# A change to a kernel

A Trainium2 kernel in raw Bass. Each change is traced through the code before it is run; then its result is given, and at the end why.

## The inputs

From the reference program:

~~~python
kernel_name = 'mk_audio_tower_d1_tok_audfeat256_r4_a49ae5'
~~~

The reference program's inputs, by name, type and shape:

~~~text
x: float32 [32, 4, 250]
L0_tok_W1: float32 [64, 4]
L0_tok_b1: float32 [64]
L0_tok_W2: float32 [64, 64]
L0_tok_b2: float32 [64]
L0_tok_W3: float32 [64, 4]
L0_tok_b3: float32 [64]
L0_tok_W4: float32 [64, 64]
L0_tok_b4: float32 [64]
L0_attn_e: float32 [4, 512, 64]
L0_attn_p: float32 [512, 64]
L0_attn_ln_scale: float32 [64]
L0_attn_W_q: float32 [8, 64, 64]
L0_attn_W_k: float32 [8, 64, 64]
L0_attn_W_v: float32 [8, 64, 64]
L0_attn_W_o: float32 [64, 512]
L0_attn_gamma: float32 [1, 8, 1, 1]
L0_ffn_gate_w: float32 [64, 16]
L0_ffn_gate_b: float32 [16]
L0_ffn_w1: float32 [16, 64, 128]
L0_ffn_b1: float32 [16, 128]
L0_ffn_w2: float32 [16, 128, 64]
L0_ffn_b2: float32 [16, 64]
L0_ffn_gamma: float32 [64]
L0_ffn_beta: float32 [64]
~~~

## The kernel

This version passes the check below. Parts that the changes do not touch are left out, as marked.

~~~python
from contextlib import ExitStack
import numpy as np
import concourse.bass as bass
from concourse import mybir
ALU = mybir.AluOpType
ACT = mybir.ActivationFunctionType
AX = mybir.AxisListType
F32 = mybir.dt.float32
F32R = mybir.dt.float32r
BF16 = mybir.dt.bfloat16
ds = bass.ds
B, D_IN, L = 32, 4, 250
D = 64
H = 8
E = 16
F = 128
G = 16
R = 128 // E
STEPS = 8
T = L // 2
PAIRS = B // 2
C = 2 * L
CH = 4
NCHUNK = PAIRS * CH
LANES = 4
ROUNDS = 2
LP = PAIRS // (ROUNDS * LANES)
EPS = 1e-5
BIG = 3.0e38
PARTS = 3
XROWS = PARTS * PARTS * D_IN
AROWS = XROWS + PARTS
HALF = 64
XK = HALF + AROWS
ONES2 = 1.0019378662109375
Q_ROW, ONE_ROW, K_ROW, S_ROWS = 64, 80, 96, 112
C_IDENT = 0
C_W1, C_W2, C_MS1, C_MS2 = 128, 129, 130, 131
C_IND = 132
C_II = C_IND + H
C_COLS = C_II + D
def constants():
# ... lines 43 to 53 left out
    c[:, C_II:C_II + D] = np.tile(np.eye(D), (2, 1))
# ... lines 55 to 58 left out
def build(nc, cst, xin, xparts, acws, w24, wqT, wkT, wvT, woT, wq, wk, gam, lns,
          gw, gb, w1, b1, w2, b2, fg, fb, out):
    with ExitStack() as ctx:
        def sb(name, shape, dt=F32):
            return ctx.enter_context(nc.sbuf_tensor(name, shape, dt))
        def sem(name):
            return ctx.enter_context(nc.semaphore(name))
        def f32(ap):
            return ap.bitcast(F32)
        bank = [ctx.enter_context(nc.psum_tensor(f"bank{i}", [128, 512], F32)) for i in range(8)]
# ... lines 69 to 72 left out
        gam_sb, lns_sb = sb("gam_sb", [128, H]), sb("lns_sb", [T, D])
        gw_sb, gb_sb = sb("gw_sb", [D, E]), sb("gb_sb", [T, E])
        b1_sb, nb1 = sb("b1_sb", [128, G]), sb("nb1", [128, G])
        w1_sb, w2_sb = sb("w1_sb", [128, G, 128]), sb("w2_sb", [128, G, D])
# ... lines 77 to 96 left out
        qkw = sb("qkw", [T, CH, S_ROWS])
        lg = sb("lg", [T, 8, CH, E])
        top = sb("top", [T, 12, CH])
        desc = sb("desc", [T, E])
        wtok = sb("wtok", [T, CH, E, R])
# ... lines 102 to 106 left out
        def phase(*tensors):
            with ExitStack() as scope:
                return [[scope.enter_context(nc.sbuf_tensor(f"{name}{j}", shape, dt)) for j in range(n)]
                        for name, n, shape, dt in tensors]
# ... lines 111 to 153 left out
        b_y, b_f, b_half, b_res = sem("b_y"), sem("b_f"), sem("b_half"), sem("b_res")
        c_ln, c_hn, c_xt, c_s1, c_lg, c_gate, c_e, c_wt, c_wbs = (
            sem(n) for n in ("c_ln", "c_hn", "c_xt", "c_s1", "c_lg", "c_gate", "c_e", "c_wt", "c_wbs"))
        c_up, c_relu, c_gated, c_gatep, c_dn = (sem(n) for n in ("c_up", "c_relu", "c_gated", "c_gatep", "c_dn"))
        c_inv, c_yz, c_yl, c_yh, c_y, c_f, c_yt, c_fin, c_gres, c_pout, c_out, c_half = (
            sem(n) for n in ("c_inv", "c_yz", "c_yl", "c_yh", "c_y", "c_f", "c_yt", "c_fin", "c_gres", "c_pout", "c_out", "c_half"))
        def full(t):
            return t[tuple(slice(None) for _ in t.shape)]
        def gate_count(p, n):
            first = min(n, 13) + max(0, n - 16)
            return n if p == 0 else GATE + (p - 1) * (GATE - 3) + first
        def wait(eng, s, value):
            if not (isinstance(value, int) and value <= 0):
                eng.wait_ge(s, value)
        W_LOADS = [(wqv_sb[0:64, :, :], wqT), (wko_sb[0:64, :, :], wkT),
                   (wqv_sb[64:128, :, :], wvT), (wko_sb[64:128, :, :], woT)]
        S_LOADS = [(c_sb, cst), (acws_sb, acws)]
        A_LOADS = [(w24_sb, w24), (gam_sb, gam)]
        B_LOADS = [(wraw[:, 0, :], wq), (wraw[:, 1, :], wk), (lns_sb, lns), (gw_sb, gw), (gb_sb, gb),
                   (w1_sb, w1), (b1_sb, b1), (w2_sb, w2), (b2raw, b2), (fg_sb, fg), (fb_sb, fb)]
        def steps(step, first):
            for p in range(first, PAIRS + 2):
                step(p, p % 2, 0 <= p - 2, 0 <= p - 1 < PAIRS, p < PAIRS, p + 1 < PAIRS)
        def first_step(p):
            return p == 1
        def lane_step(t):
            return t % LANES, t // LANES
        def units_at(t):
            return [(k, s) for k, (at, s) in enumerate(FIRST_UNITS) if at == t]
        def lane_out(j):
            return bank[2 * j + 1][0:T, :].rearrange("p (c a d) -> p a c d", c=CH, a=2)
        def tokens_a(j, i):
            return h_all[:, 2 * LANES * CH * i:2 * LANES * CH * (i + 1), :]\
                .rearrange("p (a k c) d -> p a k c d", a=2, k=LANES)[:, :, j, :, :]
        def is_g(k):
            return k >= 8 and k % 2 == 0
        def score_bank(n):
            return bank[(6, 5, 7)[n % 3]]
        def unit_bank(k):
            return bank[2 + UNIT_BANKS[UNIT_ORDER.index(k)]]
        def ev_count(p, k):
            return 16 * p + (k if p == 0 else UNIT_ORDER.index(k)) + 1
        def units(v):
            return UNIT_ORDER[slice(0, 0) if v == 0 else slice(3 * (v - 1), 3 * v) if v < 3 else slice(2 * v, 2 * v + 2)]
        def valid(q):
            return 0 <= q < PAIRS
        def wait_read(eng, q, g):
            n_act = sum(k <= g for k in ACT_GROUPS)
            if g in ACT_GROUPS:
                wait(eng, c_relu, len(ACT_GROUPS) * q + n_act)
            else:
                wait(eng, c_gated, (G - len(ACT_GROUPS)) * q + g + 1 - n_act)
        def wait_gated(eng, q, g):
            if g in ACT_GROUPS:
                wait(eng, c_gatep, len(ACT_GROUPS) * q + sum(k <= g for k in ACT_GROUPS))
            else:
                wait_read(eng, q, g)
        def up_bank(g):
            return bank[4 + g % 4]
        def replicate(eng, dst, half, rev, p0, n, s, d0):
            cols = slice(p0 * C, (p0 + n) * C)
            src = xparts[rev, :, :].rearrange("p (d c) -> (p d) c", d=D_IN)[:, cols]
            eng.dma_start(dst[half:half + XROWS, d0 * C:(d0 + n) * C],
                          src.unsqueeze(1).to_broadcast([PARTS * D_IN, PARTS, n * C])).then_inc(s, 16)
        def replicas(eng, i, halves):
            for half in halves:
                replicate(eng, xa, half, 1 if half else 0, 2 * LANES * i, 2 * LANES, a_xa[i], 2 * LANES * i)
            for half in halves:
                replicate(eng, xw, half, 0 if half else 1, 2 * LANES * i + LANES, LANES, a_xw[i], LANES * i)
        def wait_scratch(eng):
            eng.wait_ge(a_scr, 16 * PARTS)
            eng.wait_ge(s_prepg, PREP_GX)
            eng.wait_ge(a_ones, 1)
        def spread_count(p):
            return 32 + 64 * p
        def wait_spread(eng, p, u):
            if u >= 2:
                eng.wait_ge(b_dup[u - 2], spread_count(p))
            elif p > 1:
                eng.wait_ge(b_dup[u + 2], spread_count(p - 1))
        def wait_low(eng, p, u):
            if u >= 2:
                eng.wait_ge(b_low[u - 2], 32 * p)
            elif p > 1:
                eng.wait_ge(b_low[u + 2], 32 * (p - 1))
        block = ctx.enter_context(nc.Block())
        @block.sync
        def _(sp):
# ... lines 242 to 247 left out
            for i in range(ROUNDS):
                replicas(sp, i, (0, HALF) if i else (0,))
                if i == 0:
                    for dst, src in B_LOADS:
                        sp.dma_start(full(dst), full(src)).then_inc(ld_b, 16)
            def spread(p, j, u):
                sp.wait_ge(b_ev, ev_count(p, 8 + 2 * u))
                wait(sp, b_sc, 16 * (p - 1))
                for a in range(2):
                    for rows in (slice(0, 64), slice(64, 128)):
                        sp.dma_start(f32(m1[j][rows, 2 * u + a, :]), f32(mtop[u % 2][64 * a:64 * a + 64, :]))\
                            .then_inc(b_dup[u], 16)
                sp.wait_ge(b_gl, 4 * p + u + 1)
                for a in range(2):
                    sp.dma_start(f32(m2[j][0:64, 2 * u + a, :]), f32(mlow[u % 2][64 * a:64 * a + 64, :]))\
                        .then_inc(b_low[u], 16)
            def duplicate(p, j, u):
                if p > 0:
                    spread(p, j, u)
                    return
                sp.wait_ge(b_ev, 16 * p + 9 + 2 * u)
                for a in range(2):
                    sp.dma_start(f32(m1[j][64 - 64 * a:128 - 64 * a, 2 * u + a, :]),
                                 f32(m1[j][64 * a:64 * a + 64, 2 * u + a, :])).then_inc(b_dup[u], 16)
            def step_b(p, j, old2, old, new, ln):
                if new:
                    duplicate(p, j, 0)
                    duplicate(p, j, 1)
                    sp.wait_ge(b_s2, p + 1)
                    wait(sp, b_sc, 16 * (p - 1))
                    for k in range(2):
                        sp.dma_start(f32(m2[j][ONE_ROW + k:ONE_ROW + k + 1, :, :]),
                                     f32(s2[j][Q_ROW + k * H:Q_ROW + (k + 1) * H, :])).then_inc(b_row, 16)
                    duplicate(p, j, 2)
                    duplicate(p, j, 3)
            steps(step_b, 0)
            for i in range(PAIRS):
                if i < PAIRS - 1:
                    sp.wait_ge(c_pout, i + 1)
                else:
                    sp.wait_ge(c_last, 1)
                src = res if i < PAIRS - 1 else res_last
                sp.dma_start(out[ds(i * 2, 2), :, :].rearrange("b (k t) d -> t (b k) d", k=2), src[:, :, :])\
                    .then_inc(c_out, 16)
            sp.wait_ge(c_out, 16 * PAIRS)
        @block.gpsimd
        def _(gp):
            count = [0]
            def done(ins):
                count[0] += 1
                ins.then_inc(s_prepg, 1)
                gp.wait_ge(s_prepg, count[0])
# ... lines 300 to 316 left out
            done(gp.memset(qkw[:, :, ONE_ROW:ONE_ROW + 2], 1.0))
            done(gp.iota(lg[:, 7, 0, :].bitcast(mybir.dt.int32), [[-1, E]], base=E, channel_multiplier=0))
            done(gp.tensor_copy(desc[:, :], lg[:, 7, 0, :].bitcast(mybir.dt.int32)))
            gp.wait_ge(ld_s, 16 * len(S_LOADS))
            gp.wait_ge(ld_b, 16 * len(B_LOADS))
            for j in range(2):
                done(gp.tensor_copy(m2[j][K_ROW:S_ROWS, :, :],
                                    c_sb[K_ROW:S_ROWS, C_IND:C_IND + H].unsqueeze(2).to_broadcast([2 * H, H, C])))
            gp.wait_ge(s_prep, PREP_W)
            for q, src in ((0, 0), (1, 1), (2, 3)):
                done(gp.tensor_copy(wqku_hi[:, q, :], wraw[:, src, :]))
            done(gp.tensor_copy(wg_hi[:, :], wraw[:, 2, :]))
            for q, src in ((0, 0), (1, 1), (2, 3)):
                done(gp.tensor_tensor(wqku_lo[:, q, :], wraw[:, src, :], f32(wqku_hi[:, q, :]), ALU.subtract))
            done(gp.tensor_tensor(wg_lo[:, :], wraw[:, 2, :], f32(wg_hi[:, :]), ALU.subtract))
            done(gp.tensor_scalar(nb1[:, :], b1_sb[:, :], -1.0, None, ALU.mult))
            done(gp.tensor_copy(b1m[:, :], b1_sb[:, :]))
            for g in ACT_GROUPS:
                done(gp.memset(b1m[:, g:g + 1], 0.0))
            done(gp.tensor_tensor(b2p[:, :, :], w2_sb[:, :, :], b1m[:, :].unsqueeze(2).to_broadcast([128, G, D]), ALU.mult))
            for n in (8, 4, 2, 1):
                done(gp.tensor_tensor(b2p[:, 0:n, :], b2p[:, 0:n, :], b2p[:, n:2 * n, :], ALU.add))
            done(gp.tensor_scalar(b2f[:, :], b2raw[:, :], 1.0 / R, None, ALU.mult))
            done(gp.tensor_tensor(b2f[:, :], b2f[:, :], b2p[:, 0, :], ALU.add))
            assert count[0] == PREP_G
            lns4 = lns_sb[:, :].unsqueeze(1).unsqueeze(1).to_broadcast([T, CH, 2, D])
            gneg4 = gneg[0:T, :].unsqueeze(1).unsqueeze(1).to_broadcast([T, CH, 2, H])
            def wide(t):
                return t.unsqueeze(2).to_broadcast([T, CH, D])
            def centred(p, s_out):
                gp.tensor_tensor(hc[:, :, :], h_all[:, ds(p * CH, CH), :], wide(aggr[:, :, 0]), ALU.subtract)\
                    .then_inc(s_out, 1)
            def b_scales(p):
# ... lines 350 to 365 left out
            def b_tokens(p):
                gp.wait_ge(b_inv, 7 * p + 7)
                centred(p, b_hc)
                gp.wait_ge(b_hc, p + 1)
                gp.tensor_tensor(z[:, :, :], hc[:, :, :], wide(inv[:, 6, :]), ALU.mult).then_inc(b_z, 1)
                gp.wait_ge(b_z, p + 1)
                wait(gp, b_xt, p)
                gp.tensor_tensor(xn[:, :, :, :], z[:, :, :].unsqueeze(2).to_broadcast([T, CH, 2, D]),
                                 lns4, ALU.mult).then_inc(b_xn, 1)
            def step_b(p, j, old2, old, new, ln):
# ... lines 376 to 380 left out
                if new:
# ... lines 382 to 389 left out
                    gp.tensor_tensor(
                        qkw[:, :, Q_ROW:Q_ROW + 2 * H].rearrange("p c (a h) -> p c a h", a=2),
                        qk[:, :, 0, :].unsqueeze(2).to_broadcast([T, CH, 2, H]), gneg4, ALU.mult).then_inc(b_qkw, 1)
                    gp.tensor_tensor(
                        qkw[:, :, K_ROW:K_ROW + 2 * H].rearrange("p c (a h) -> p c a h", a=2),
                        qk[:, :, 1, :].unsqueeze(2).to_broadcast([T, CH, 2, H]), gneg4, ALU.mult).then_inc(b_qkw, 1)
                if ln:
                    if p == 0:
# ... lines 398 to 418 left out
            def gate_group(q, g):
                n = len(ACT_GROUPS) * q + ACT_GROUPS.index(g)
                gp.wait_ge(c_relu, n + 1)
                gp.wait_ge(c_wbs, q + 1)
                wait(gp, c_dn, 8 * q + g // 2 - 3)
                gp.tensor_tensor(gated[g % 8][:, :], relu_sb[n % 3][:, :], wb[q % 2][:, :], ALU.mult).then_inc(c_gatep, 1)
            def c_total(q):
                gp.wait_ge(c_yl, q + 1)
                gp.wait_ge(c_yh, q + 1)
                wait(gp, c_f, q)
                gp.tensor_tensor(y_moe[:, :], y_low[:, :], y_high[:, :], ALU.add).then_inc(c_y, 1)
            def c_result(q, n):
                if n == 0:
                    gp.wait_ge(c_yz, q + 1)
                    gp.tensor_tensor(yz[:, 1, :, :], yz[:, 0, :, :], fg_sb[:, :].unsqueeze(1).to_broadcast([T, CH, D]),
                                     ALU.mult).then_inc(c_gres, 1)
                else:
                    gp.wait_ge(c_gres, 2 * q + 1)
                    gp.tensor_tensor(yz[:, 2, :, :], yz[:, 1, :, :], fb_sb[:, :].unsqueeze(1).to_broadcast([T, CH, D]),
                                     ALU.add).then_inc(c_gres, 1)
                    gp.wait_ge(c_gres, 2 * q + 2)
# ... lines 440 to 442 left out
            def step_c(p):
                if p < PAIRS + 2:
                    c_scales(p + 1)
                if p == PAIRS:
                    gp.wait_ge(b_res, PAIRS)
                    gp.tensor_tensor(h_fb[:, :, :], h_all[:, (PAIRS - 1) * CH:PAIRS * CH, :],
                                     fb_sb[:, :].unsqueeze(1).to_broadcast([T, CH, D]), ALU.add).then_inc(c_hfb, 1)
                for n, g in enumerate(ACT_GROUPS):
                    if valid(p - 1):
# ... lines 452 to 461 left out
        def _(act):
            for dst, src in S_LOADS:
                act.dma_start(full(dst), full(src)).then_inc(ld_s, 16)
            for dst, src in W_LOADS:
                act.dma_start(full(dst), full(src)).then_inc(ld_w, 16)
            for dst, src in A_LOADS:
                act.dma_start(full(dst), full(src)).then_inc(ld_a, 16)
            act.wait_ge(a_table, 1)
            act.activation(spare2[:, :], spare[:, :], ACT.Relu)
            wait_scratch(act)
            replicas(act, 0, (HALF,))
            def evac(j, i, k):
                act.wait_ge(a_mm[j], i * STEPS + k + 1)
                ps = bank[2 * j][:, 0:C].rearrange("p (b l) -> p b l", b=2)
                if k < STEPS - 1:
                    act.activation(st_a[j][:, :, 1:L + 1], ps, ACT.Relu).then_inc(a_sa[j], 1)
                else:
                    wait(act, a_c[j], i)
                    act.activation(sh0[j][0:64, :, 1:L], ps[0:64, :, 0:L - 1], ACT.Relu)
                    act.activation(sh1[j][64:128, :, 0:L - 1], ps[64:128, :, L - 2::-1], ACT.Relu)\
                        .then_inc(a_sa[j], 1)
# ... lines 483 to 497 left out
            def round_b(p, j):
                act.wait_ge(b_xt, p + 1)
                wait(act, b_s1, p)
                act.activation(rnd1[:, :], bank[0][:, 0:C], ACT.Copy).then_inc(b_rnd, 1)
                wait(act, b_sc, 16 * (p - 1))
                act.activation(s2[j][0:64, :], bank[0][0:64, 0:C], ACT.Copy).then_inc(b_rnd, 1)
            def round_rows(p):
                act.wait_ge(b_qt, p + 1)
                wait(act, b_s2, p)
                act.activation(rnd2[64:S_ROWS, :], bank[0][64:S_ROWS, 0:C], ACT.Copy).then_inc(b_rnd2, 1)
            def unit(p, j, k, src):
                act.wait_ge(b_pj, ev_count(p, k))
                if is_g(k) and p > 0:
                    u = (k - 8) // 2
                    wait_spread(act, p, u)
                    act.wait_ge(b_gl, 4 * p + u - 1)
                    act.activation(mtop[u % 2][:, :], src[:, 0:C], ACT.Copy).then_inc(b_ev, 1)
                elif is_g(k):
                    for a in range(2):
                        last = act.activation(m1[j][64 * a:64 * a + 64, k - 8 + a, :],
                                              src[64 * a:64 * a + 64, 0:C], ACT.Copy)
                    last.then_inc(b_ev, 1)
                elif k < 8:
                    wait(act, b_sum, 8 * p + k - 1)
                    act.activation(sq[k % 2][:, :, :], src[0:T, :].rearrange("p (h d) -> p h d", h=H), ACT.Square)\
                        .then_inc(b_ev, 1)
                else:
                    wait(act, b_pv, 8 * (p - 1))
                    act.activation(u_sb[j][:, (k - 8) // 2, :], src[0:T, :], ACT.Copy).then_inc(b_ev, 1)
            def first_pair(t):
                if t == FIRST_TOKENS:
                    act.wait_ge(s_prepg, PREP_G)
                    act.wait_ge(b_xt, 1)
                    act.activation(rnd1[:, :], bank[0][:, 0:C], ACT.Copy).then_inc(b_rnd, 1)
                    act.wait_ge(b_rnd, 1)
                    act.activation(s2[0][0:64, :], f32(rnd1[0:64, :]), ACT.Copy).then_inc(b_rnd, 1)
                for k, s in units_at(t):
                    unit(0, 0, k, bank[2 * lane_step(s)[0]])
                if t == FIRST_ROWS:
                    round_rows(0)
# ... lines 538 to 540 left out
            def evac_y(p, b):
                act.wait_ge(b_pv, 8 * p + 4 * b + 4)
                wait(act, b_f, p)
                act.activation(y_att[b][:, :], bank[1][:, 0:L], ACT.Copy).then_inc(b_y, 1)
            def step_b(p, j, old2, old, new, ln):
                def exps(v, c):
                    n = 2 * v + c
                    n += 16 * (p - 1)
                    act.wait_ge(b_sc, n + 1)
                    wait(act, b_pv, 8 * (p - 1) + v + 1 - PROBS)
                    act.activation(prob[(8 * (p - 1) + v) % PROBS][:, :, c, :], score_bank(n)[0:T, 0:C].rearrange("p (h l) -> p h l", h=2),
                                   ACT.Exp).then_inc(b_exp, 1)
# ... lines 553 to 572 left out
            def start_c(v):
                if v == 0:
                    normed(0)
                if v == 1:
                    tokens_c(0)
                if v == 5:
                    gate_weights(0)
                if v == 6:
                    normed(1)
                if v == 7:
                    tokens_c(1)
                    token_weights(0)
            def step_b_tail(p, j, old2, old, new, ln):
                if p == PAIRS + 1:
                    evac_y(p - 2, 1)
                else:
                    step_b(p, j, old2, old, new, ln)
            def tokens_c(q):
                act.wait_ge(c_xt, q + 1)
                if q < 2:
                    act.wait_ge(b_dup[q + 2], spread_count(PAIRS - 1))
                act.activation(cs1[q % 3][:, :], bank[2][:, 0:C], ACT.Copy).then_inc(c_s1, 1)
            def normed(q):
                act.wait_ge(c_inv, 3 * q + 3)
                wait(act, c_xt, q)
                wait(act, c_half, q - 3)
                for c in range(CH):
                    last = act.activation(cxn[q % 4][:, c, :, :], h_all[:, q * CH + c, :].unsqueeze(1).to_broadcast([T, 2, D]),
                                          ACT.Identity, bias=cnb[:, 0, c:c + 1], scale=cinv[:, 0, c:c + 1])
                last.then_inc(c_hn, 1)
            def result(q):
                act.wait_ge(c_inv, 3 * (q + 4) + 3)
                wait(act, c_gres, 2 * q - 1)
                for c in range(CH):
                    last = act.activation(yz[:, 0, c, :], yt[:, c, :], ACT.Identity, bias=cnb[:, 1, c:c + 1],
                                          scale=cinv[:, 1, c:c + 1])
                last.then_inc(c_yz, 1)
            def gate_weights(p):
                act.wait_ge(c_gate, gate_count(p, GATE_D))
                if p == 0:
                    act.activation(top[:, 7, :], top[:, 6, :], ACT.Exp).then_inc(c_e, 1)
                else:
                    act.activation(top[:, 9, :], top[:, 6, :], ACT.Sigmoid, scale=-1.0)
                    act.activation(top[:, 10, :], top[:, 6, :], ACT.Sigmoid).then_inc(c_e, 1)
            def token_weights(p):
                act.wait_ge(c_wt, p + 1)
                wait(act, c_gated, (G - len(ACT_GROUPS)) * (p - 1))
                wait(act, c_gatep, len(ACT_GROUPS) * (p - 1))
                act.activation(wb[p % 2][:, :], bank[3][:, 0:C], ACT.Copy).then_inc(c_wbs, 1)
            def slot_c(p, v):
                q = p - 1
                if v == 3 and valid(p - 2):
                    act.wait_ge(c_dn, 8 * (p - 2) + 8)
                    wait(act, c_y, p - 2)
                    act.activation(y_low[:, :], bank[0][:, 0:C], ACT.Copy).then_inc(c_yl, 1)
                    if p - 2 < PAIRS - 1:
                        act.activation(y_high[:, :], bank[1][:, 0:C], ACT.Copy).then_inc(c_yh, 1)
                if v == 4 and valid(p):
                    gate_weights(p)
                for g in (2 * v, 2 * v + 1):
                    if valid(q) and g in ACT_GROUPS:
                        n = len(ACT_GROUPS) * q + ACT_GROUPS.index(g)
                        act.wait_ge(c_up, 8 * q + v + 1)
                        wait(act, c_gatep, n - 2)
                        act.activation(relu_sb[n % 3][:, :], up_bank(g)[:, 0:C], ACT.Relu, bias=b1_sb[:, g:g + 1])\
                            .then_inc(c_relu, 1)
                if v == 1 and valid(p + 1):
                    normed(p + 1)
                if v == 5 and 0 <= p - 3 < PAIRS - 1:
                    result(p - 3)
                if v == 3 and valid(p + 1):
                    tokens_c(p + 1)
                if v == 6 and valid(p):
                    token_weights(p)
# ... lines 647 to 651 left out
        def _(dve):
            count = [0]
            def done(ins):
                count[0] += 1
                ins.then_inc(s_prep, 1)
                dve.wait_ge(s_prep, count[0])
# ... lines 658 to 661 left out
            dve.wait_ge(a_split, 1)
            dve.tensor_tensor(x_res[:, :, :], x_in[:, :, :], x_part[:, :, 0, :], ALU.subtract).then_inc(a_split, 1)
            dve.wait_ge(a_split, 2)
            dve.tensor_copy(x_part[:, :, 1, :], x_res[:, :, :]).then_inc(a_split, 1)
            dve.wait_ge(a_split, 3)
            dve.tensor_tensor(x_part[:, :, 2, :], x_res[:, :, :], x_part[:, :, 1, :], ALU.subtract).then_inc(a_split, 1)
            dve.wait_ge(ld_s, 16 * len(S_LOADS))
            dve.tensor_tensor(awt[:, 0, 0, :], acws_sb[0:XK, 0, :], acws_sb[0:XK, 1, :], ALU.add)
# ... lines 670 to 677 left out
            def weights():
                dve.wait_ge(ld_a, 16 * len(A_LOADS))
                dve.tensor_scalar(g2[:, :], gam_sb[:, :], 2.0, None, ALU.mult)
                dve.tensor_scalar(gneg[:, :], gam_sb[:, :], -1.0, None, ALU.mult)
                done(dve.tensor_scalar(cap_lo[:, :], gam_sb[:, :], 0.0, None, ALU.is_lt))
                done(dve.tensor_scalar(cap_hi[:, :], cap_lo[:, :], BIG, 1.0, ALU.mult, ALU.add))
                dve.wait_ge(s_wprod, 1)
                dve.tensor_tensor(wraw[:, 2, :].rearrange("p (h d) -> p h d", h=H),
                                  bank[6][:, :].rearrange("p (h d) -> p h d", h=H),
                                  g2[:, :].unsqueeze(2).to_broadcast([128, H, D]), ALU.mult)
                done(dve.tensor_copy(wraw[:, 3, :], bank[7][:, :]))
                assert count[0] == PREP_W
            def evac(j, i, k):
                dve.wait_ge(a_mm[j], i * STEPS + k + 1)
                ps = bank[2 * j + 1][:, 0:C].rearrange("p (b l) -> p b l", b=2)
                if k < STEPS - 1:
                    dve.tensor_scalar(st_b[j][:, :, 1:L + 1], ps, 0.0, None, ALU.max).then_inc(a_sb[j], 1)
                else:
                    wait(dve, a_c[j], i)
                    dve.tensor_scalar(sh1[j][0:64, :, 1:L], ps[0:64, :, 0:L - 1], 0.0, None, ALU.max)
                    dve.tensor_scalar(sh0[j][64:128, :, 0:L - 1], ps[64:128, :, L - 2::-1], 0.0, None, ALU.max)\
                        .then_inc(a_sb[j], 1)
            def body_a(i):
# ... lines 701 to 705 left out
                for j in range(1, LANES, 2):
                    dve.wait_ge(a_c[j], i + 1)
                    wait(dve, a_t[j], i)
                    dve.tensor_scalar(miu[j][:, :], bank[2 * j][:, 0:C], 0.0, None, ALU.max).then_inc(a_miu[j], 1)
                for j in range(0, LANES, 2):
                    dve.wait_ge(a_t[j], i + 1)
                    dve.tensor_copy(tokens_a(j, i), lane_out(j)).then_inc(a_h[j], 1)
            def norm(p, s_ln):
                norm_stats(p, s_ln)
                norm_aggr(p, s_ln)
            def norm_stats(p, s_ln):
                for c in range(CH):
                    last = dve.bn_stats(stats[:, c, :], h_all[:, ds(p * CH + c, 1), :])
                last.then_inc(s_ln, 1)
            def norm_aggr(p, s_ln):
                dve.wait_ge(s_ln, 2 * p + 1)
                wait(dve, b_xn if s_ln is b_ln else c_hn, p)
                dve.memset(spare[:, :], 0.0)
                for c in range(CH):
                    last = dve.bn_aggr(aggr[:, c, :], stats[:, c, :])
                last.then_inc(s_ln, 1)
            def stack_b(p, j):
                dve.wait_ge(b_rnd, 2 * p + (2 if p else 1))
                wait(dve, b_sc, 16 * (p - 1))
                dve.scalar_tensor_tensor(s1[j][:, :], f32(rnd1[:, :]), c_sb[:, C_MS1:C_MS1 + 1],
                                         bank[0][:, 0:C], ALU.mult, ALU.add).then_inc(b_s1, 1)
            def stack_rows(p, j):
                dve.wait_ge(b_rnd2, p + 1)
                dve.scalar_tensor_tensor(s2[j][64:S_ROWS, :], f32(rnd2[64:S_ROWS, :]),
                                         c_sb[64:S_ROWS, C_MS2:C_MS2 + 1], bank[0][64:S_ROWS, 0:C],
                                         ALU.mult, ALU.add).then_inc(b_s2, 1)
            def square_sum(p, n):
                if n == 0:
                    wait(dve, b_qkw, 2 * p)
                dve.wait_ge(b_sum, 8 * p + n + 1)
                dve.tensor_reduce(qk[:, n // 2, n % 2, :], sq2[n % 2][:, :, :], AX.X, ALU.add).then_inc(b_red, 1)
            def low_part(p, j, k, src):
                dve.wait_ge(b_ev, ev_count(p, k))
                if p > 0:
                    u = (k - 8) // 2
                    wait_low(dve, p, u)
                    dve.tensor_tensor(mlow[u % 2][:, :], src[:, 0:C], f32(mtop[u % 2][:, :]), ALU.subtract)\
                        .then_inc(b_gl, 1)
                    return
                for a in range(2):
                    rows, h = slice(64 * a, 64 * a + 64), k - 8 + a
                    last = dve.tensor_tensor(m2[j][0:64, h, :], src[rows, 0:C], f32(m1[j][rows, h, :]), ALU.subtract)
                last.then_inc(b_gl, 1)
            def first_pair(t):
# ... lines 755 to 780 left out
            def residual(p, k):
                rows = h_all[:, ds(p * CH, CH), :]
                part = bank[0][0:T, :].rearrange("p (c a d) -> p c a d", c=CH, a=2)[:, :, k, :]
                if k == 0:
                    dve.wait_ge(b_f, p + 1)
                    dve.tensor_tensor(z2[:, :, :], part, rows, ALU.add).then_inc(b_half, 1)
                else:
                    dve.wait_ge(b_half, p + 1)
                    dve.tensor_tensor(rows, part, z2[:, :, :], ALU.add).then_inc(b_res, 1)
            def step_b(p, j, old2, old, new, ln):
                def caps(v, hh):
                    h = (2 * v + hh) % H
                    dve.wait_ge(b_exp, 16 * (p - 1) + 2 * v + 2)
                    part = prob[(8 * (p - 1) + v) % PROBS][:, hh, :, :]
                    dve.tensor_scalar(part, part, cap_hi[0:T, h:h + 1], cap_lo[0:T, h:h + 1], ALU.min, ALU.max)\
                        .then_inc(b_cap, 1)
                def unit(k):
                    if 2 <= k < 8:
                        square_sum(p, k - 2)
                    if is_g(k):
                        low_part(p, j, k, unit_bank(k))
# ... lines 802 to 829 left out
            def start_c(v):
                if v >= 2:
                    for g in (2 * v - 4, 2 * v - 3):
                        group_c(0, g)
            def c_stats(q):
                for c in range(CH):
                    last = dve.bn_stats(stats[:, c, :], h_all[:, q * CH + c, :])
                last.then_inc(c_ln, 1)
            def c_aggr(q):
                dve.wait_ge(c_ln, 2 * q + 1)
                wait(dve, c_inv, 3 * q)
                for c in range(CH):
                    last = dve.bn_aggr(cagg[:, 0, c, :], stats[:, c, :])
                last.then_inc(c_ln, 1)
            def step_b_tail(p, j, old2, old, new, ln):
                if p == PAIRS + 1:
                    pass
                else:
                    step_b(p, j, old2, old, new, ln)
            def gate_step(p, n):
                def done(ins):
                    ins.then_inc(c_gate, 1)
                def wide(t):
                    return t.unsqueeze(2).to_broadcast([T, CH, E])
                dsc = desc[:, :].unsqueeze(1).to_broadcast([T, CH, E])
                if n == 0:
                    dve.wait_ge(c_lg, p + 1)
                else:
                    dve.wait_ge(c_gate, gate_count(p, n - 1 if n == GATE_D else n))
                if n == 0:
                    parts = bank[3][0:T, 0:CH * E].rearrange("p (c e) -> p c e", c=CH)
                    done(dve.tensor_tensor(lg[:, 0, :, :], parts, gb_sb[:, :].unsqueeze(1).to_broadcast([T, CH, E]),
                                           ALU.add))
                k, src = (0, lg[:, 0, :, :]) if n < 7 else (1, lg[:, 3, :, :])
                if n in (1, 7):
                    done(dve.tensor_reduce(top[:, 2 * k, :], src, AX.X, ALU.max))
                if n in (2, 9):
                    done(dve.tensor_tensor(lg[:, 1, :, :], src, wide(top[:, 2 * k, :]), ALU.is_equal))
                if n in (3, 10):
                    done(dve.tensor_tensor(lg[:, 5, :, :], lg[:, 1, :, :], dsc, ALU.mult))
                if n in (4, 11):
                    done(dve.tensor_reduce(top[:, 2 * k + 1, :], lg[:, 5, :, :], AX.X, ALU.max))
                if n in (5, 12):
                    done(dve.tensor_tensor(lg[:, 2 + 2 * k, :, :], lg[:, 5, :, :], wide(top[:, 2 * k + 1, :]),
                                           ALU.is_equal))
                if n == 6:
                    done(dve.scalar_tensor_tensor(lg[:, 3, :, :], lg[:, 2, :, :], -BIG, lg[:, 0, :, :],
                                                  ALU.mult, ALU.add))
                if n == 8:
                    done(dve.tensor_tensor(top[:, 6, :], top[:, 2, :], top[:, 0, :], ALU.subtract))
                if n == (13 if p == 0 else 16):
                    dve.wait_ge(c_e, p + 1)
                if n == 13:
                    done(dve.tensor_scalar(top[:, 8, :], top[:, 7, :], 1.0, None, ALU.add))
                if n == 14:
                    done(dve.reciprocal(top[:, 9, :], top[:, 8, :]))
                if n == 15:
                    done(dve.tensor_tensor(top[:, 10, :], top[:, 9, :], top[:, 7, :], ALU.mult))
                if n == 16:
                    dve.tensor_tensor(lg[:, 5, :, :], lg[:, 2, :, :], wide(top[:, 9, :]), ALU.mult)
                    done(dve.tensor_tensor(lg[:, 6, :, :], lg[:, 4, :, :], wide(top[:, 10, :]), ALU.mult))
                if n == 17:
                    wait(dve, c_wt, p)
                    first, second = (lg[:, k, :, :].unsqueeze(3).to_broadcast([T, CH, E, R]) for k in (5, 6))
                    done(dve.tensor_tensor(wtok[:, :, :, :], first, second, ALU.add))
            def fused(q, g):
                dve.wait_ge(c_up, 8 * q + g // 2 + 1)
                dve.wait_ge(c_wbs, q + 1)
                wait(dve, c_dn, 8 * q + g // 2 - 3)
                dve.scalar_tensor_tensor(gated[g % 8][:, :], up_bank(g)[:, 0:C], nb1[:, g:g + 1], wb[q % 2][:, :],
                                         ALU.max, ALU.mult).then_inc(c_gated, 1)
            def with_input(q, k):
                part = bank[2][0:T, :].rearrange("p (c a d) -> p c a d", c=CH, a=2)[:, :, k, :]
                if k == 0:
                    dve.wait_ge(c_f, q + 1)
                    dve.wait_ge(c_hn, q + 1)
                    dve.tensor_tensor(yh[:, :, :], part, cxn[q % 4][:, :, 0, :], ALU.add).then_inc(c_half, 1)
                else:
                    dve.wait_ge(c_half, q + 1)
                    wait(dve, c_yz, q)
                    dve.tensor_tensor(yt[:, :, :], part, yh[:, :, :], ALU.add).then_inc(c_yt, 1)
            def result(q):
                dve.wait_ge(c_yt, q + 1)
                wait(dve, c_inv, 3 * (q + 4))
                for c in range(CH):
                    last = dve.bn_stats(stats2[:, c, :], yt[:, c, :])
                last.then_inc(c_fin, 1)
                dve.wait_ge(c_fin, 2 * q + 1)
                for c in range(CH):
                    last = dve.bn_aggr(cagg[:, 1, c, :], stats2[:, c, :])
                last.then_inc(c_fin, 1)
            def last_sum(q):
                dve.wait_ge(c_yl, q + 1)
                dve.wait_ge(c_dn, 8 * q + 8)
                dve.wait_ge(c_f, q)
                dve.tensor_tensor(y_moe[:, :], bank[1][:, 0:C], y_low[:, :], ALU.add).then_inc(c_y, 1)
            def last_result(q):
                dve.wait_ge(c_fin, 2 * q + 2)
                for c in range(CH):
                    last = dve.scalar_tensor_tensor(y_fg[:, c, :], yt[:, c, :], cagg[:, 1, c, 0:1], fg_sb[:, :],
                                                    ALU.subtract, ALU.mult)
                last.then_inc(c_yfg, 1)
                dve.wait_ge(c_yfg, 1)
# ... lines 933 to 940 left out
            GATE_AT = {2: (0,), 3: (1, 2, 3), 4: (4, 5, 6), 5: (7, 8, 9), 6: (10, 11), 7: (12, 16), 8: (17,)}
# ... lines 942 to 972 left out
        def _(pe):
# ... lines 974 to 983 left out
            def xterms(j, i, k):
                p0 = (2 * i * LANES + j) * C
                p1, q = p0 + LANES * C, (i * LANES + j) * C
                lo, hi = slice(0, AROWS), slice(HALF, XK)
                a, b = bank[2 * j], bank[2 * j + 1]
                x1 = xw[:, q:q + C] if k % 2 else xa[:, p1:p1 + C]
                pe.matmul(a[0:64, 0:C], acw[lo, 0, :], xa[lo, p0:p0 + C], start=True, stop=k == 0)
                pe.matmul(b[64:128, 0:C], acw[hi, 0, :], xa[hi, p0:p0 + C], start=True, stop=k == 0)
                pe.matmul(a[64:128, 0:C], acw[lo, 0, :], x1[lo, :], start=True, stop=k == 0)
                return pe.matmul(b[0:64, 0:C], acw[hi, 0, :], x1[hi, :], start=True, stop=k == 0)
            def states(j):
                lo, hi = slice(0, 64), slice(64, 128)
                for src, cols in ((st_a[j], lo), (st_b[j], hi)):
                    for rows, dst in ((lo, bank[2 * j]), (hi, bank[2 * j + 1])):
                        last = pe.matmul(dst[cols, 0:C].rearrange("p (b l) -> p b l", b=2), w24_sb[rows, 0, :],
                                         src[rows, :, 0:L], start=False, stop=True)
                return last
            def bank_free(j, i, k):
                held = (k - 1) * LANES + j
                if i == ROUNDS - 1 and held == FIRST_TOKENS - 1:
                    pe.wait_ge(b_s1, 1)
                if i == ROUNDS - 1 and held == FIRST_ROWS - 1:
                    pe.wait_ge(b_s2, 1)
                for n, (t, s) in enumerate(FIRST_UNITS):
                    if i == ROUNDS - 1 and s == held:
                        if is_g(n):
                            pe.wait_ge(b_gl, (n - 8) // 2 + 1)
                        else:
                            pe.wait_ge(b_ev, n + 1)
# ... lines 1013 to 1057 left out
            def tokens_b(p):
                pe.wait_ge(b_xn, p + 1)
                wait(pe, b_s2, p)
                for c in range(CH):
                    last = pe.transpose(bank[0][:, c * T:(c + 1) * T],
                                        xn[:, c, :, :].rearrange("p a d -> p (a d)"), ident[0:T, 0:T])
                last.then_inc(b_xt, 1)
            def rows_b(p):
                pe.wait_ge(b_qkw, 2 * p + 2)
                wait(pe, b_res, p - 1)
                for c in range(CH):
                    last = pe.transpose(bank[0][0:S_ROWS, c * T:(c + 1) * T], qkw[:, c, :], ident[0:T, 0:T])
                last.then_inc(b_qt, 1)
            def project(j, k, dst):
                c, q = (k // 2, k % 2) if k < 8 else ((k - 8) // 2, 2)
                for hi_lo, first in ((0, True), (1, False)):
                    if not is_g(k):
                        w = (wqku_hi, wqku_lo)[hi_lo]
                        last = pe.matmul(dst[0:T, :], s1[j][:, c * T:(c + 1) * T], w[:, q, :],
                                         start=first, stop=not first)
                    else:
                        w = (wg_hi, wg_lo)[hi_lo]
                        last = pe.matmul(dst[:, 0:C], w[:, (k - 8) * 64:(k - 6) * 64],
                                         s1[j][:, :], start=first, stop=not first)
                last.then_inc(b_pj, 1)
            def first_pair(t):
                def emptied(s):
                    lane, step = lane_step(s)
                    pe.wait_ge(a_sa[lane], (ROUNDS - 1) * STEPS + step + 1)
                    return lane
# ... lines 1088 to 1114 left out
            def fold_b(p):
                pe.wait_ge(b_y, 2 * p + 2)
                for c in range(CH):
                    last = pe.transpose(bank[0][0:T, c * 128:(c + 1) * 128],
                                        y_att[c // 2][:, (c % 2) * T:(c % 2 + 1) * T], ident)
                last.then_inc(b_f, 1)
# ... lines 1121 to 1187 left out
            def start_c(v):
                if v == 1:
                    pe.wait_ge(b_ev, 16 * PAIRS)
                    pe.wait_ge(b_gl, 4 * PAIRS)
                    tokens_c(0)
                if v == 2:
                    logits(0)
                if v == 7:
                    tokens_c(1)
                    weights_c(0)
            def step_b_tail(p, j, old2, old, new, ln):
                if p == PAIRS + 1:
                    for n in (6, 7):
                        for hh in range(2):
                            products(p - 2, n, j, hh)
                else:
                    step_b(p, j, old2, old, new, ln)
            LO, HI = slice(0, 64), slice(64, 128)
            def up(q, v):
                if v == 0:
                    pe.wait_ge(c_s1, q + 1)
                for g in (2 * v, 2 * v + 1):
                    wait_read(pe, *((q, g - 4) if g >= 4 else (q - 1, g + 12)))
                for cols in (LO, HI):
                    for g, rows in ((2 * v, LO), (2 * v + 1, HI)):
                        last = pe.matmul(up_bank(g)[cols, 0:C], w1_sb[rows, g, cols], cs1[q % 3][rows, :],
                                         start=True, stop=True)
                last.then_inc(c_up, 1)
            def extra(q):
                pe.wait_ge(c_wbs, q + 1)
                for cols, part in ((LO, slice(0, L)), (HI, slice(L, C))):
                    for rows, y in ((LO, bank[0]), (HI, bank[1])):
                        pe.matmul(y[cols, part], b2f[rows, :], wb[q % 2][rows, part], start=False, stop=False,
                                  skip_group_check=True)
            def down(q, v):
                if v == 0 and q == 0:
                    pe.wait_ge(b_res, PAIRS)
                for g in (2 * v, 2 * v + 1):
                    wait_gated(pe, q, g)
                for rows, y, copied in ((LO, bank[0], c_yl), (HI, bank[1], c_yh)):
                    if v == 0:
                        wait(pe, copied, q)
                    for g, cols in ((2 * v, LO), (2 * v + 1, HI)):
                        last = pe.matmul(y[cols, 0:C], w2_sb[rows, g, :], gated[g % 8][rows, :],
                                         start=v == 0, stop=v == 7, skip_group_check=True)
                last.then_inc(c_dn, 1)
            def logits(p):
                pe.wait_ge(c_s1, p + 1)
                wait(pe, c_wbs, p)
                for c in range(CH):
                    for lo, hi in ((0, 64), (64, T)):
                        last = pe.matmul(bank[3][lo:hi, c * E:(c + 1) * E], cs1[p % 3][LO, c * T + lo:c * T + hi],
                                         gw_sb[:, :], start=True, stop=True)
                last.then_inc(c_lg, 1)
            def tokens_c(q):
                pe.wait_ge(c_hn, q + 1)
                wait(pe, c_yt, q - 3)
                for c in range(CH):
                    last = pe.transpose(bank[2][:, c * T:(c + 1) * T],
                                        cxn[q % 4][:, c, :, :].rearrange("p a d -> p (a d)"), ident[0:T, 0:T])
                last.then_inc(c_xt, 1)
            def weights_c(p):
                pe.wait_ge(c_gate, gate_count(p, GATE))
                wait(pe, c_wbs, p)
                for c in range(CH):
                    last = pe.transpose(bank[3][:, c * T:(c + 1) * T],
                                        wtok[:, c, :, :].rearrange("p e r -> p (e r)"), ident[0:T, 0:T])
                last.then_inc(c_wt, 1)
            def fold_c(q):
                pe.wait_ge(c_y, q + 1)
                pe.wait_ge(c_s1, min(q + 4, PAIRS))
                for c in range(CH):
                    last = pe.transpose(bank[2][0:T, c * 128:(c + 1) * 128], y_moe[:, c * T:(c + 1) * T], ident)
                last.then_inc(c_f, 1)
            def slot_c(p, v):
                if valid(p - 1):
                    up(p - 1, v)
                if p == 1 and v == 1:
                    fold_b(PAIRS - 1)
                if v == 0 and valid(p):
                    logits(p)
                if v == 3:
                    if valid(p + 1):
                        tokens_c(p + 1)
                if v == 6:
                    if valid(p):
                        weights_c(p)
                    if valid(p - 2):
                        fold_c(p - 2)
                if v < 3 and valid(p - 2):
                    down(p - 2, v + 5)
                if v >= 3 and valid(p - 1):
                    down(p - 1, v - 3)
                if v == 3 and valid(p - 1):
                    extra(p - 1)
# ... lines 1283 to 1286 left out
SPLIT = (1, 3, 4)
FIRST_NORM, FIRST_TOKENS, FIRST_ROWS, SECOND_NORM, THIRD_NORM = 0, 9, 21, 17, 27
FIRST_UNITS = ((11, 9), (11, 10), (13, 11), (13, 12), (15, 13), (15, 14), (17, 15), (17, 16),
               (18, 17), (19, 18), (20, 19), (22, 21), (23, 22), (24, 23), (25, 24), (26, 25))
UNIT_ORDER = (8, 0, 1, 2, 10, 3, 4, 5, 6, 7, 9, 12, 11, 14, 13, 15)
UNIT_BANKS = (0, 1, 2, 1, 0, 2, 1, 2, 0, 1, 2, 0, 1, 2, 1, 0)
PREP_A = 5
PREP_W = 8
PREP_GX = 1
PREP_GA = PREP_GX + 6 * LANES
PREP_G = PREP_GA + 36
GATE_D = 9
PROBS = 6
ACT_GROUPS = (1, 4, 6, 9, 12, 14)
GATE = 18
def kernel(**inputs):
    import concourse.bacc as bacc
    from concourse.bass_utils import run_bass_kernel_spmd
    def a(name):
        return np.asarray(inputs[name])
    def rows(x, n):
        return np.broadcast_to(x[None], (n,) + x.shape)
    def stacked(w, bias, halves):
        o = np.zeros((128, D), np.float32)
        for r in range(halves):
            if w is not None:
                o[r * HALF:r * HALF + XROWS] = np.tile(np.repeat(w.T, PARTS, axis=0), (PARTS, 1))
            o[r * HALF + XROWS:r * HALF + AROWS] = bias
        return o
# ... lines 1316 to 1321 left out
    arrays = {
# ... lines 1323 to 1326 left out
        "w24": np.stack([np.tile(W2T, (2, 1)), np.tile(W4T, (2, 1))], axis=1),
# ... lines 1328 to 1331 left out
        "wq": np.tile(w_q.transpose(1, 0, 2).reshape(D, H * D), (2, 1)),
        "wk": np.tile(w_k.transpose(1, 0, 2).reshape(D, H * D), (2, 1)),
# ... lines 1334 to 1337 left out
        "w1": np.tile(w1.transpose(1, 2, 0, 3).reshape(D, G, 128), (2, 1, 1)),
# ... lines 1339 to 1346 left out
    for name, v in arrays.items():
        v = np.ascontiguousarray(v)
        ins[f"in_{name}"] = v
        args[name] = nc.dram_tensor(f"in_{name}", v.shape, mybir.dt.from_np(v.dtype), kind="ExternalInput").ap()
    out = nc.dram_tensor("out", (B, L, D), F32, kind="ExternalOutput").ap()
    xparts = nc.dram_tensor("xparts", (2, PARTS, D_IN * B * L), BF16, kind="Internal").ap()
# ... lines 1353 to 1356 left out
~~~

## The check

Each version is built for the chip and then run in the instruction-level simulator with its race detector on. The run must end, and the outputs must be finite and agree with the reference within bounds. A version can fail by a data race, a semaphore race, a deadlock, NaN or inf, wrong values, a read of memory that it has not written, or a refusal by the build. The simulator fills memory that was never written with NaN and refuses most reads of bytes that still belong to an earlier tile.

## Change 1, to the kernel above

~~~diff
--- before.py
+++ after.py
@@ -187,6 +187,12 @@
                 .rearrange("p (a k c) d -> p a k c d", a=2, k=LANES)[:, :, j, :, :]
         def is_g(k):
             return k >= 8 and k % 2 == 0
+        def gate_ps(k):
+            slot = {0: 0, 1: 1, 3: 1, 5: 2}[k]
+            return bank[3][0:T, C + slot * CH * E:C + (slot + 1) * CH * E].rearrange("p (c e) -> p c e", c=CH)
+        def weight_ps(k):
+            at = C + 3 * CH * E + (k - 9) * CH
+            return bank[3][0:T, at:at + CH]
         def score_bank(n):
             return bank[(6, 5, 7)[n % 3]]
         def unit_bank(k):
@@ -612,8 +618,8 @@
                 if p == 0:
                     act.activation(top[:, 7, :], top[:, 6, :], ACT.Exp).then_inc(c_e, 1)
                 else:
-                    act.activation(top[:, 9, :], top[:, 6, :], ACT.Sigmoid, scale=-1.0)
-                    act.activation(top[:, 10, :], top[:, 6, :], ACT.Sigmoid).then_inc(c_e, 1)
+                    act.activation(weight_ps(9), top[:, 6, :], ACT.Sigmoid, scale=-1.0)
+                    act.activation(weight_ps(10), top[:, 6, :], ACT.Sigmoid).then_inc(c_e, 1)
             def token_weights(p):
                 act.wait_ge(c_wt, p + 1)
                 wait(act, c_gated, (G - len(ACT_GROUPS)) * (p - 1))
@@ -858,22 +864,22 @@
                     dve.wait_ge(c_gate, gate_count(p, n - 1 if n == GATE_D else n))
                 if n == 0:
                     parts = bank[3][0:T, 0:CH * E].rearrange("p (c e) -> p c e", c=CH)
-                    done(dve.tensor_tensor(lg[:, 0, :, :], parts, gb_sb[:, :].unsqueeze(1).to_broadcast([T, CH, E]),
+                    done(dve.tensor_tensor(gate_ps(0), parts, gb_sb[:, :].unsqueeze(1).to_broadcast([T, CH, E]),
                                            ALU.add))
-                k, src = (0, lg[:, 0, :, :]) if n < 7 else (1, lg[:, 3, :, :])
+                k, src = (0, gate_ps(0)) if n < 7 else (1, gate_ps(3))
                 if n in (1, 7):
                     done(dve.tensor_reduce(top[:, 2 * k, :], src, AX.X, ALU.max))
                 if n in (2, 9):
-                    done(dve.tensor_tensor(lg[:, 1, :, :], src, wide(top[:, 2 * k, :]), ALU.is_equal))
+                    done(dve.tensor_tensor(gate_ps(1), src, wide(top[:, 2 * k, :]), ALU.is_equal))
                 if n in (3, 10):
-                    done(dve.tensor_tensor(lg[:, 5, :, :], lg[:, 1, :, :], dsc, ALU.mult))
+                    done(dve.tensor_tensor(gate_ps(5), gate_ps(1), dsc, ALU.mult))
                 if n in (4, 11):
-                    done(dve.tensor_reduce(top[:, 2 * k + 1, :], lg[:, 5, :, :], AX.X, ALU.max))
+                    done(dve.tensor_reduce(top[:, 2 * k + 1, :], gate_ps(5), AX.X, ALU.max))
                 if n in (5, 12):
-                    done(dve.tensor_tensor(lg[:, 2 + 2 * k, :, :], lg[:, 5, :, :], wide(top[:, 2 * k + 1, :]),
+                    done(dve.tensor_tensor(lg[:, 2 + 2 * k, :, :], gate_ps(5), wide(top[:, 2 * k + 1, :]),
                                            ALU.is_equal))
                 if n == 6:
-                    done(dve.scalar_tensor_tensor(lg[:, 3, :, :], lg[:, 2, :, :], -BIG, lg[:, 0, :, :],
+                    done(dve.scalar_tensor_tensor(gate_ps(3), lg[:, 2, :, :], -BIG, gate_ps(0),
                                                   ALU.mult, ALU.add))
                 if n == 8:
                     done(dve.tensor_tensor(top[:, 6, :], top[:, 2, :], top[:, 0, :], ALU.subtract))
@@ -882,15 +888,15 @@
                 if n == 13:
                     done(dve.tensor_scalar(top[:, 8, :], top[:, 7, :], 1.0, None, ALU.add))
                 if n == 14:
-                    done(dve.reciprocal(top[:, 9, :], top[:, 8, :]))
+                    done(dve.reciprocal(weight_ps(9), top[:, 8, :]))
                 if n == 15:
-                    done(dve.tensor_tensor(top[:, 10, :], top[:, 9, :], top[:, 7, :], ALU.mult))
+                    done(dve.tensor_tensor(weight_ps(10), weight_ps(9), top[:, 7, :], ALU.mult))
                 if n == 16:
-                    dve.tensor_tensor(lg[:, 5, :, :], lg[:, 2, :, :], wide(top[:, 9, :]), ALU.mult)
-                    done(dve.tensor_tensor(lg[:, 6, :, :], lg[:, 4, :, :], wide(top[:, 10, :]), ALU.mult))
+                    dve.tensor_tensor(gate_ps(5), lg[:, 2, :, :], wide(weight_ps(9)), ALU.mult)
+                    done(dve.tensor_tensor(lg[:, 6, :, :], lg[:, 4, :, :], wide(weight_ps(10)), ALU.mult))
                 if n == 17:
                     wait(dve, c_wt, p)
-                    first, second = (lg[:, k, :, :].unsqueeze(3).to_broadcast([T, CH, E, R]) for k in (5, 6))
+                    first, second = (t.unsqueeze(3).to_broadcast([T, CH, E, R]) for t in (gate_ps(5), lg[:, 6, :, :]))
                     done(dve.tensor_tensor(wtok[:, :, :, :], first, second, ALU.add))
             def fused(q, g):
                 dve.wait_ge(c_up, 8 * q + g // 2 + 1)
~~~

### Trace

1. The hunks in order.
 - Hunk 1 adds `gate_ps(k)`, a view of `bank[3][0:T, ...]` from column `C + slot * CH * E`, and `weight_ps(k)`, a view from `C + 3 * CH * E + (k - 9) * CH`.
 - Hunk 2 sends the two Sigmoid outputs of `gate_weights` (p > 0) from `top[:, 9]` and `top[:, 10]` to `weight_ps(9)` and `weight_ps(10)`.
 - Hunk 3 moves `lg` slots 0, 1, 3 and 5 in steps n = 0 to 12 of `gate_step` to `gate_ps`; slots 1 and 3 share a place.
 - Hunk 4 moves the weights of n = 14 and 15, the first product of n = 16 and the first input of n = 17. No semaphore line changes.

2. Columns of `gate_ps`. The constants give L = 250, T = 125, `C = 2 * L` = 500, CH = 4, E = 16, so CH * E = 64. Slot 0 is 500:564, slot 1 is 564:628 and slot 2 is 628:692. The tensor is `nc.psum_tensor(f"bank{i}", [128, 512], F32)`, with columns 0 to 511. Does any slot fit? Only 500 to 511 of slot 0 exist: 12 of 64 columns. Slots 1 and 2 begin past the end.

3. Columns of `weight_ps`. For k = 9, `at` = 500 + 192 + 0 = 692, so 692:696. For k = 10 it is 696:700. Both lie wholly past column 511. In bytes, 692 * 4 = 2768, while the Trainium skill's PSUM page gives a bank 2 KiB per partition, 512 fp32 values. Could the `C` here be another, smaller name? Both helpers sit in `build` and take no such parameter, and the neighbouring code uses the same `C` as `bank[0][:, 0:C]`. It is the module constant 500.

4. Which is met first when the code is laid down? The scalar block comes before the vector block, and there `gate_weights(p)` with p = 1 calls `weight_ps(9)`, a slice 692:696 of a 512-wide tensor. For p = 0 it still writes `top[:, 7, :]`. On the vector queue, `gate_step(0, 0)` uses `gate_ps(0)`, 500:564, for its first output. So even the first pair leaves the bank, independently of scheduling.

5. Could clipping in the slice save it? If 500:564 were cut to 500:512, the rearrange with c = 4 would give e = 3, against `gb_sb` broadcast to [125, 4, 16]; slots 1 and 2 and the weights would be empty. That cannot be valid either. If nothing were cut, the bytes would fall past the end of `bank3` in the partition, where the next bank may stand. No reading keeps the views inside the tensor. How the builder words the stop is not printed.

6. Operand legality aside from bounds. n = 3 reads `gate_ps(1)` from PSUM and `dsc` from SBUF. n = 6 reads `lg[:, 2]` and `gate_ps(0)`. n = 15 reads `weight_ps(9)` and `top[:, 7]`. n = 16 reads `lg[:, 2]` with `weight_ps(9)`, then `lg[:, 4]` with `weight_ps(10)`. n = 17 reads `gate_ps(5)` and `lg[:, 6]`. Each has one PSUM tensor input, which the skill's PSUM page allows to VectorE, and fp32 outputs are legal. That part is sound.

7. Slot sharing. Slot 1 holds the equality mask from n = 2 and is read at n = 3; n = 6 then writes `gate_ps(3)` there, and n = 7 and n = 9 read it. But n = 9 reads `gate_ps(3)` as `src` and writes `gate_ps(1)`: the same columns, elementwise in place. The last need of the masked logits is n = 9, since n = 10 reads the new mask. The reuse agrees with the values needed.

8. Tensor engine use of `bank[3]`. `logits(p)` writes 0:64 and raises `c_lg`, on which n = 0 waits. `weights_c(p)` writes 0:500 only after `pe.wait_ge(c_gate, gate_count(p, GATE))`. The next `logits` has `wait(pe, c_wbs, p)`. If the columns did exist in this bank, these lines would keep PE out of the gate steps.

9. Scalar against vector engine, p = 1. `gate_weights` waits `c_gate` for `gate_count(1, 9)` = 18 + 0 + 9 = 27, reached once n = 8 is done. Step n = 9 waits `gate_count(1, 8)` = 26, and n = 10 waits 28. So the Sigmoids and n = 9 to 12 are unordered until `dve.wait_ge(c_e, p + 1)` at n = 16. In the old code their targets were separate SBUF bytes. With both in one PSUM bank and quadrant, simultaneous access would be a collision by the same skill page, even at disjoint columns. This second fault depends on the addresses resolving to a bank at all.

10. If the columns ran on into the following bank, `up_bank(0)` is `bank[4]`. `up` waits for its readers through `wait_read`, which names no gate step, so PE is not ordered there against all the gate values. This too is secondary to the bounds.

11. Waits elsewhere: `c_gate`, `c_e` and `c_wt` keep their counts, since each `done` is still one increment and the Sigmoid pair still raises `c_e` once. No deadlock is found in the printed lines; the `group_c` body is left out, but it is not needed here.

12. Weighing: the certain fault is that every new view reaches beyond the 512 columns of `bank[3]`: 500:564, 564:628, 628:692, 692:696 and 696:700. It precedes the possible ACT and DVE bank conflict of step 9. The forecast is an out-of-bounds access, with a refusal by the build as the nearest alternative form of the same fault.

Verdict before the run: it reads memory that it has not written, or goes out of bounds (chance of passing: 3 in 100).

### Result

The version was refused by the build.

~~~text
IndexError: slice (Some(692), Some(696), None) for dimension 1 is out of range [0, 512] for [128, 512]
  line 656, in _: slot_c(p, v)
  line 637, in slot_c: gate_weights(p)
  line 621, in gate_weights: act.activation(weight_ps(9), top[:, 6, :], ACT.Sigmoid, scale=-1.0)
  line 195, in weight_ps: return bank[3][0:T, at:at + CH]
~~~

## Trying a fix

Step 3 found this fault: `weight_ps(9)` asks for columns 692 to 696 of `bank[3]`, whose dimension ends at 512. Both helpers need a base of `CH * E` = 64, past the logits. Step 9's overlap in the bank then becomes real and needs ordering too.

~~~diff
--- before.py
+++ after.py
@@ -190,7 +190,7 @@
         def gate_ps(k):
             slot = {0: 0, 1: 1, 3: 1, 5: 2}[k]
-            return bank[3][0:T, C + slot * CH * E:C + (slot + 1) * CH * E].rearrange("p (c e) -> p c e", c=CH)
+            return bank[3][0:T, (slot + 1) * CH * E:(slot + 2) * CH * E].rearrange("p (c e) -> p c e", c=CH)
         def weight_ps(k):
-            at = C + 3 * CH * E + (k - 9) * CH
+            at = 4 * CH * E + (k - 9) * CH
             return bank[3][0:T, at:at + CH]
         def score_bank(n):
@@ -615,5 +615,5 @@
                 last.then_inc(c_yz, 1)
             def gate_weights(p):
-                act.wait_ge(c_gate, gate_count(p, GATE_D))
+                act.wait_ge(c_gate, gate_count(p, GATE_D if p == 0 else 13))
                 if p == 0:
                     act.activation(top[:, 7, :], top[:, 6, :], ACT.Exp).then_inc(c_e, 1)
@@ -634,6 +634,4 @@
                     if p - 2 < PAIRS - 1:
                         act.activation(y_high[:, :], bank[1][:, 0:C], ACT.Copy).then_inc(c_yh, 1)
-                if v == 4 and valid(p):
-                    gate_weights(p)
                 for g in (2 * v, 2 * v + 1):
                     if valid(q) and g in ACT_GROUPS:
@@ -650,4 +648,5 @@
                     tokens_c(p + 1)
                 if v == 6 and valid(p):
+                    gate_weights(p)
                     token_weights(p)
             steps(step_b_tail, 1)
~~~

The views become 64:256 and 256:264, clear of the logits and dead before `weights_c` overwrites 0:500. For p > 0 the Sigmoids follow n = 12 and precede n = 16, so ACT and DVE take turns in the bank. The later call could deadlock through left-out vector order, but it stands just before `token_weights`, which already waits for n = 17. The risk looks small. Chance of passing: 85 in 100.

The patched version deadlocked.

~~~text
DeadlockException: Deadlock detected!
simulate(): machine quiescent with 7 timeline(s) still parked — deadlock:
  Core 0: ACT waits for PE, PE waits for DVE, DVE waits for ACT.
  Core 0: ACT is stuck at I-4365 (EventSemaphore, just before kernel.py:641): c_up (Sem190) is 6 and must be >= 7. PE I-11823 (Matmult, kernel.py:1218) would add 1, but comes 4 instructions after I-11819, where PE is stuck; 121 more instructions would add to it.
  Core 0: PE is stuck at I-11819 (EventSemaphore, just before kernel.py:1218): c_gated (Sem192) is 5 and must be >= 6. DVE I-6617 (TensorScalarPtr, kernel.py:904) would add 1, but comes 3 instructions after I-6612, where DVE is stuck; 154 more instructions would add to it.
[cut]
~~~

### A second try, on top of the first

The run shows the first fault gone: the slices build. The deadlock is the first patch's own. ACT waits for `c_up` 7 at its v = 6 Relu, ahead of the moved `gate_weights(1)`. PE's `up(0, 6)` owes that count, but wants `c_gated` 6, which is `fused(0, 8)`. DVE owes that product and waits for ACT, likely at `c_e` in n = 16, three instructions earlier; the cut message does not name that wait. So `gate_weights` must stand before the v = 6 Relu and still wait for n = 12. Slot 5 serves: groups 10 and 11 are not in `ACT_GROUPS`, so no Relu lies between, and every Relu through group 9 has been issued. The call goes before `result`, so that it inherits no wait from there.

~~~diff
--- before.py
+++ after.py
@@ -643,4 +643,6 @@
                 if v == 1 and valid(p + 1):
                     normed(p + 1)
+                if v == 5 and valid(p):
+                    gate_weights(p)
                 if v == 5 and 0 <= p - 3 < PAIRS - 1:
                     result(p - 3)
@@ -648,5 +650,4 @@
                     tokens_c(p + 1)
                 if v == 6 and valid(p):
-                    gate_weights(p)
                     token_weights(p)
             steps(step_b_tail, 1)
~~~

In the stuck run DVE had likely passed n = 12 with only the Relus through group 9 issued, so ACT can do the Sigmoids in slot 5 and raise `c_e`. DVE then reaches `fused(0, 8)`, PE `up(0, 6)` and ACT group 12. The counts and columns stay as they were. What remains is a hidden vector wait on a later `result`, or a PSUM rule that the deadlock hid; both look unlikely. Chance of passing: 86 in 100.

The patched version passed the check.

The run confirms that the columns fit and that the waits finish; the patched version was not run on a chip. The patch cures the fault and keeps every move into `bank[3]`. It gives up the overlap of the Sigmoids with n = 9 to 12. Putting the Sigmoids in slot 5 relied partly on the left-out DVE loop. No run tested the wait for n = 12 alone, so the need for it rests on the bank rule.

## Why change 1 failed

The rule is in the message and in the declaration of the tensor: a slice must stay inside the declared width, and it is checked as the Python runs. Before the change these values lay in slots of `lg` and `top` in SBUF, inside their declared shapes. The deadlock of the first try has its own rule: on an in-order queue, an increment must not stand behind a wait that needs it, here through PE and DVE.

On a chip. The build refuses this version, so no program exists and nothing reaches a chip.

The trace in hindsight. Steps 2 to 4 found the fault, with its first call and exact slice. The false step is 12: "The forecast is an out-of-bounds access, with a refusal by the build as the nearest alternative form". It assumed that the view could survive into a program that runs. Step 5 left this open with "How the builder words the stop is not printed". Yet both slice ends and the shape are fixed while the Python builds the kernel, so the natural place for the stop is the slice itself. Step 5 itself showed that a clipped slice could not serve `gate_ps(0)`.

Step 10's spill into the next bank cannot arise, as no such view is made. Step 9's conflict of ACT with DVE was never reached in the failing version. It would have become possible once the views fitted in `bank[3]`; in the patched version the Sigmoids stand after n = 12 and before n = 16.

To carry over. When a change places new views in a tensor, work out the end of each slice, which may equal the declared width but not pass it; a constant slice past that width stops the build, so it is a refusal and not a run-time access.
